# A change to a kernel

A Trainium2 kernel in Tile. Each change is traced through the code before it is run; then its result is given, and at the end why.

## The inputs

From the reference program:

~~~python
kernel_name = 'mk_conv_preact_d2_conv_nchw16_601811'
def setup_inputs(seed: int = 0):
    np.random.seed(seed)
    _w = jnp.asarray
    def _rec_inputs():
        import jax
        import jax.numpy as jnp
        _gk = jax.random.key(seed)
        x = -0.0003929 + 0.9999 * jax.random.normal(jax.random.fold_in(_gk, 1), (16, 16, 256, 256), jnp.float32)
        return x
    x = _rec_inputs()
    def _L0_conv_setup():
        import jax, jax.numpy as jnp
        import numpy as np
        K_SIZE = 3
        PAD = K_SIZE // 2
        def _diag_L(n, k):
            half = k // 2
            d = np.zeros(n, dtype=np.float32)
            d[:half] = 1.0
            d[n - half:] = 1.0
            if 2 * half < k:
                d[half] = 1.0
            return d
        def _circular_pad(w, H, W, k, p):
            w = jnp.roll(jnp.pad(jnp.flip(w, -1), ((0, 0), (0, 0), (0, 0), (0, W - k))), -p, axis=-1)
            w = jnp.roll(jnp.pad(jnp.flip(w, -2), ((0, 0), (0, 0), (0, H - k), (0, 0))), -p, axis=-2)
            return w
        key = jax.random.key(seed)
        kx, kw = jax.random.split(key)
        x = jax.random.normal(kx, (16, 16, 256, 256), dtype=jnp.float32)
        weight = jax.random.normal(kw, (16, 16, 3, 3), dtype=jnp.float32) * (2.0 / (16 * 9)) ** 0.5
        return {'x': x, 'weight': weight}
    _L0_conv_all = _L0_conv_setup()
    _L0_conv_in = {k: v for k, v in _L0_conv_all.items() if k in ('weight', )}
    del _L0_conv_all
    def _L1_conv_setup():
        import jax, jax.numpy as jnp
        import numpy as np
        TWO_PI = 2.0 * np.pi
        def _fftfreq(n, d):
            k = (jnp.arange(n) + n // 2) % n - n // 2
            return k.astype(jnp.float32) / (n * d)
        key = jax.random.key(seed)
        ks = jax.random.split(key, 7)
        B, Cin, Cout, Ny, Nx, M1, M2 = (16, 16, 16, 256, 256, 4, 4)
        scale = 1.0 / (Cin * Cout)
        def crand(k, shape):
            kr, ki = jax.random.split(k)
            return (scale * jax.random.uniform(kr, shape) + 1j * scale * jax.random.uniform(ki, shape)).astype(jnp.complex64)
        x = jax.random.normal(ks[0], (B, Cin, Ny, Nx), dtype=jnp.float32)
        ty = jnp.arange(Ny, dtype=jnp.float32).reshape(1, Ny)
        tx = jnp.arange(Nx, dtype=jnp.float32).reshape(1, Nx)
        weights_pole1 = crand(ks[1], (Cin, Cout, M1))
        weights_pole2 = crand(ks[2], (Cin, Cout, M2))
        weights_residue = crand(ks[3], (Cin, Cout, M1, M2))
        return {'x': x, 'ty': ty, 'tx': tx, 'weights_pole1': weights_pole1, 'weights_pole2': weights_pole2, 'weights_residue': weights_residue}
    _L1_conv_all = _L1_conv_setup()
    _L1_conv_in = {k: v for k, v in _L1_conv_all.items() if k in ('ty', 'tx', 'weights_pole1', 'weights_pole2', 'weights_residue', )}
    del _L1_conv_all
    return {
        "x": x,
        "L0_conv_weight": _L0_conv_in["weight"],
        "L1_conv_ty": _L1_conv_in["ty"],
        "L1_conv_tx": _L1_conv_in["tx"],
        "L1_conv_weights_pole1": _L1_conv_in["weights_pole1"],
        "L1_conv_weights_pole2": _L1_conv_in["weights_pole2"],
        "L1_conv_weights_residue": _L1_conv_in["weights_residue"],
    }
~~~

## The kernel

This version passes the check below. Parts that the changes do not touch are left out, as marked.

~~~python
from contextlib import ExitStack
import numpy as np
import concourse.bass as bass
import concourse.tile as tile
from concourse import mybir
from concourse.masks import make_identity
from concourse._compat import with_exitstack
FP = mybir.dt.float32
AF = mybir.ActivationFunctionType
ALU = mybir.AluOpType
AX = mybir.AxisListType
PSUM = bass.MemoryType.PSUM
DRAM = bass.MemoryType.DRAM
C = 16
N = 256
P = 128
NT = 43
NPAIR = 22
NFY = 129
PAD = 1024
PI = float(np.pi)
@with_exitstack
def conv_then_laplace_kernel(ctx: ExitStack, tc: tile.TileContext, a: dict, out: bass.AP):
    nc = tc.nc
    x = a["x"]
    B = x.shape[0]
    SB = 4 * B
    cp = ctx.enter_context(tc.tile_pool(name="const", bufs=1))
    dp = ctx.enter_context(tc.tile_pool(name="scratch", bufs=1, space=DRAM))
    def const(name, shape, src=None):
        t = cp.tile(shape, FP, name=name, tag=name)
        nc.sync.dma_start(out=t, in_=a[name] if src is None else src)
        return t
    tabs = cp.tile([P, 2, 2, N], FP, name="tabs", tag="tabs")
    nc.sync.dma_start(out=tabs[:, 0], in_=a["tab_cos"].rearrange("(h p) n -> p h n", p=P))
# ... lines 36 to 39 left out
    ident = cp.tile([P, P], FP, name="ident", tag="ident")
    make_identity(nc, ident)
    o2 = cp.tile([P, B, 2, 64], FP, name="o2", tag="o2")
    vD = [dp.tile([N, C, N], FP, name=f"vD{b}", tag=f"vD{b}") for b in range(B)]
    x1D = dp.tile([32, N * B * P + PAD], FP, name="x1D", tag="x1D")
    x1nD = dp.tile([N, B, 32], FP, name="x1nD", tag="x1nD")
    wD = dp.tile([2, P, B, C * N + 64], FP, name="wD", tag="wD")
    cD = dp.tile([P, 2, C, N], FP, name="cD", tag="cD")
    eD = dp.tile([2, P, C, N], FP, name="eD", tag="eD")
    def omega(o, k, d):
        nc.vector.tensor_scalar(o, k, d, 2.0 * PI, ALU.mult, ALU.mult)
    step = cp.tile([P, 2, 2], FP, name="step", tag="step")
    nc.sync.dma_start(out=step[:, 0], in_=a["ty"][:, 0:2].to_broadcast([P, 2]))
    nc.sync.dma_start(out=step[:, 1], in_=a["tx"][:, 0:2].to_broadcast([P, 2]))
    rd = cp.tile([P, 2], FP, name="rd", tag="rd")
    nc.vector.tensor_tensor(rd, step[:, :, 1], step[:, :, 0], ALU.subtract)
    nc.vector.tensor_scalar(rd, rd, float(N), None, ALU.mult)
    nc.vector.reciprocal(rd, rd)
# ... lines 58 to 60 left out
    tp = ptab.enter_context(tc.tile_pool(name="tables", bufs=1))
    vmr = tp.tile([P, 2, B, C], FP, name="vmr", tag="vmr")
    hat = [tp.tile([P, 2, C, P], FP, name=f"hat{j}", tag=f"hat{j}") for j in range(2)]
    coef = [tp.tile([P, C, C, 4, 2], FP, name=f"coef{j}", tag=f"coef{j}") for j in range(2)]
    p1 = ExitStack()
    wp = p1.enter_context(tc.tile_pool(name="conv_w", bufs=1))
    xp = p1.enter_context(tc.tile_pool(name="xt", bufs=2))
    vp = p1.enter_context(tc.tile_pool(name="vt", bufs=2))
    sp = p1.enter_context(tc.tile_pool(name="stats", bufs=2))
    sw = p1.enter_context(tc.tile_pool(name="setup", bufs=1))
    pc = p1.enter_context(tc.tile_pool(name="p_conv", bufs=4, space=PSUM))
    pst = p1.enter_context(tc.tile_pool(name="p_stat", bufs=2, space=PSUM))
    psu = p1.enter_context(tc.tile_pool(name="p_setup", bufs=2, space=PSUM))
    def load1(name, shape):
        t = wp.tile(shape, FP, name=name, tag=name)
        nc.sync.dma_start(out=t, in_=a[name])
        return t
    wband = load1("wband", [P, 3, 96])
    imask = load1("imask", [P, 96])
    g128 = load1("g128", [P, P])
    g96 = load1("g96", [96, 96])
    m16 = load1("m16", [96, C])
    wt1 = load1("wt1", [P, 2, NPAIR, 2])
    wt2 = load1("wt2", [96, 2, NPAIR, 2])
    ones = wp.tile([96, P], FP, name="ones", tag="ones")
    nc.vector.memset(ones, 1.0)
    def sqrt_eps(sd, var, eps, tmp):
        nc.vector.tensor_scalar(var, var, eps, None, ALU.add)
        nc.scalar.activation(sd, var, AF.Sqrt)
        nc.vector.reciprocal(tmp, sd)
        nc.vector.tensor_tensor(tmp, tmp, var, ALU.mult)
        nc.vector.tensor_tensor(sd, sd, tmp, ALU.add)
        nc.vector.tensor_scalar(sd, sd, 0.5, None, ALU.mult)
    def group_sums(st, n, wt, gmat, tag):
        f = st.rearrange("p t (h s) -> p t h s", s=3)
        mean, m2 = f[:, :, :, 1], f[:, :, :, 2]
        tmp = sp.tile([P, NPAIR, 2], FP, name=f"tmp{tag}", tag=f"tmp{tag}")[:n]
        dev = sp.tile([P, NPAIR, 2], FP, name=f"dev{tag}", tag=f"dev{tag}")[:n]
        s = sp.tile([P, 4], FP, name=f"sum{tag}", tag=f"sum{tag}")[:n]
        nc.vector.tensor_tensor(tmp, mean, wt[:, 0], ALU.mult)
        nc.vector.tensor_reduce(s[:, 0:1], tmp, AX.XY, ALU.add)
        ps = pst.tile([P, 32], FP, name="ps_stat", tag="ps_stat")
        nc.tensor.matmul(ps[:n, 0:1], lhsT=gmat, rhs=s[:, 0:1], start=True, stop=True)
        nc.vector.tensor_copy(s[:, 1:2], ps[:n, 0:1])
        nc.vector.tensor_scalar(dev, mean, s[:, 1:2], None, ALU.subtract)
        nc.vector.tensor_tensor(dev, dev, dev, ALU.mult)
        nc.vector.tensor_tensor(dev, dev, wt[:, 0], ALU.mult)
        nc.vector.tensor_tensor(tmp, m2, wt[:, 1], ALU.mult)
        nc.vector.tensor_tensor(tmp, tmp, dev, ALU.add)
        nc.vector.tensor_reduce(s[:, 2:3], tmp, AX.XY, ALU.add)
        return s
    def load_x(b):
        t = xp.tile([P, NT, N + 2], FP, name="xt", tag="xt")
        st = sp.tile([P, NPAIR, 6], FP, name="xst", tag="xst")
        for yi in range(8):
            eng = (nc.sync, nc.gpsimd)[yi % 2]
            t0 = 1 if yi == 0 else 0
            r0 = 6 * t0 - 1 + yi
            rows = slice(16 * yi, 16 * yi + 16)
            eng.dma_start(out=t[rows, t0 : NT - 1, 1 : N + 1], in_=x[b, :, r0 : 6 * 41 + yi : 6, :])
            r = (249 + yi) % N
            eng.dma_start(out=t[rows, NT - 1, 1 : N + 1], in_=x[b, :, r, :])
            if yi == 0:
                eng.dma_start(out=t[rows, 0, 1 : N + 1], in_=x[b, :, N - 1, :])
        for j in range(NPAIR):
            nc.vector.bn_stats(st[:, j, :], t[:, 2 * j : min(2 * j + 2, NT), 1 : N + 1])
        s = group_sums(st, P, wt1, g128, "x")
        ps = pst.tile([P, 32], FP, name="ps_stat", tag="ps_stat")
        nc.tensor.matmul(ps[:, 0:1], lhsT=g128, rhs=s[:, 2:3], start=True, stop=True)
        q = sp.tile([P, 8], FP, name="xq", tag="xq")
        var, sd, tmp, r, nb = (q[:, j : j + 1] for j in range(5))
        nc.vector.tensor_copy(var, ps[:, 0:1])
        sqrt_eps(sd, var, 1e-5, tmp)
        nc.vector.reciprocal(r, sd)
        nc.vector.tensor_scalar(nb, s[:, 1:2], r, -1.0, ALU.mult, ALU.mult)
        wc = sp.tile([P, 96], FP, name="wc", tag="wc")
        nc.vector.scalar_tensor_tensor(wc, imask, sd, wband[:, 1, :], ALU.mult, ALU.add)
        for t0 in range(0, NT, 11):
            ts = slice(t0, min(t0 + 11, NT))
            nc.scalar.activation(
                t[:, ts, 1 : N + 1], t[:, ts, 1 : N + 1], AF.Identity, bias=nb, scale=r
            )
            nc.gpsimd.tensor_copy(t[:, ts, 0:1], t[:, ts, N : N + 1])
            nc.gpsimd.tensor_copy(t[:, ts, N + 1 : N + 2], t[:, ts, 1:2])
        return t, wc, s
    def conv(b, loaded):
        t, wc, s = loaded
        mean = s[0:96, 1:2]
        st = sp.tile([P, NPAIR, 6], FP, name="vst", tag="vst")[:96]
        for t0 in range(0, NT, 8):
            n = min(8, NT - t0)
            vt = vp.tile([96, 8, N], FP, name="vt", tag="vt")
            for j in range(0, n, 2):
                m = min(2, n - j)
                ps = pc.tile([96, 2, N], FP, name="ps_conv", tag="ps_conv")
                for tap in (0, 1, 2):
                    nc.tensor.matmul(
                        ps[:, :m],
                        lhsT=wc if tap == 1 else wband[:, tap, :],
                        rhs=t[:, t0 + j : t0 + j + m, 2 - tap : 2 - tap + N],
                        start=tap == 0,
                        stop=tap == 2,
                    )
                nc.scalar.activation(vt[:, j : j + m], ps[:, :m], AF.Identity, bias=mean)
                nc.vector.bn_stats(st[:, (t0 + j) // 2, :], vt[:, j : j + m])
            if t0 + n < NT:
                n_full = n
            else:
                n_full = n - 1
                last = vD[b][N - 6 : N].rearrange("yo c x -> (yo c) x")
                nc.sync.dma_start(out=last[32:96], in_=vt[32:96, n - 1])
            nc.sync.dma_start(
                out=vD[b][6 * t0 : 6 * (t0 + n_full)].rearrange("(t yo) c x -> (yo c) t x", yo=6),
                in_=vt[:, :n_full],
            )
        return st
    def v_stats(b, st):
        s = group_sums(st, 96, wt2, g96, "v")
        r = sp.tile([96, 2, C], FP, name="vrhs", tag="vrhs")
        nc.vector.tensor_scalar(r[:, 0], m16, s[:, 0:1], None, ALU.mult)
        nc.vector.tensor_scalar(r[:, 1], m16, s[:, 2:3], None, ALU.mult)
        ps = pst.tile([P, 32], FP, name="ps_stat", tag="ps_stat")
        nc.tensor.matmul(ps, lhsT=ones, rhs=r.rearrange("p s c -> p (s c)"), start=True, stop=True)
        q = sp.tile([P, 4, C], FP, name="vq", tag="vq")
        mean, var, sd, tmp = (q[:, j] for j in range(4))
        nc.vector.tensor_copy(q[:, 0:2].rearrange("p s c -> p (s c)"), ps)
        sqrt_eps(sd, var, 1e-5, tmp)
        nc.vector.reciprocal(vmr[:, 0, b], sd)
        nc.vector.tensor_scalar(mean, mean, -1.0, None, ALU.mult)
        nc.vector.tensor_tensor(vmr[:, 1, b], mean, vmr[:, 0, b], ALU.mult)
    def make_hat(side):
        kcol = sw.tile([P, 2], FP, name="s_kcol", tag="s_kcol")
# ... lines 193 to 195 left out
        re = [sw.tile([P, n], FP, name="s_re", tag=f"s_re{h}") for h in range(2)]
        im = [sw.tile([P, n], FP, name="s_im", tag=f"s_im{h}") for h in range(2)]
        for cc in (slice(0, n // 2), slice(n // 2, n)):
            pb = sw.tile([P, n // 2, 2], FP, name="s_pb", tag="s_a")
            nc.sync.dma_start(out=pb, in_=a[f"pole{side + 1}"][cc].partition_broadcast(P))
            for h in range(2):
                w, r = im[h][:, cc], re[h][:, cc]
                den = sw.tile([P, n // 2], FP, name="s_den", tag="s_b")
                nc.vector.tensor_scalar(w, pb[:, :, 1], -1.0, kcol[:, h : h + 1], ALU.mult, ALU.add)
                nc.gpsimd.tensor_tensor(den, w, w, ALU.mult)
                nc.gpsimd.tensor_tensor(r, pb[:, :, 0], pb[:, :, 0], ALU.mult)
                nc.gpsimd.tensor_tensor(den, den, r, ALU.add)
                nc.vector.reciprocal(den, den)
                nc.gpsimd.tensor_tensor(r, pb[:, :, 0], den, ALU.mult)
                nc.vector.scalar_tensor_tensor(w, w, -1.0, den, ALU.mult, ALU.mult)
        neg = [sw.tile([P, n], FP, name="s_neg", tag=("s_a", "s_b")[h]) for h in range(2)]
        for h in range(2):
            nc.gpsimd.tensor_scalar(neg[h], re[h], -1.0, None, ALU.mult)
        hv = hat[side].rearrange("p h i (m r) -> p h (i m) r", r=2)
        for yc in range(2):
            yy = slice(yc * P, yc * P + P)
            for half in range(2):
                cc = slice(half * 512, half * 512 + 512)
                for ri in range(2):
                    ps = psu.tile([P, 512], FP, name="ps_setup", tag="ps_setup")
                    for h in range(2):
                        first, second = ((neg, im), (im, re))[ri]
                        nc.tensor.matmul(
                            ps, lhsT=cosT[:, h, yy], rhs=first[h][:, cc], start=h == 0, stop=False
                        )
                        nc.tensor.matmul(
                            ps, lhsT=sinT[:, h, yy], rhs=second[h][:, cc], start=False, stop=h == 1
                        )
                    nc.scalar.copy(hv[:, yc, cc, ri], ps)
    def make_coef():
        rs = sw.tile([P, C, 4, 2], FP, name="s_rs", tag="s_a")
        nc.sync.dma_start(out=rs, in_=a["res_kq"])
        u = sw.tile([P, 4, C, 4], FP, name="s_u", tag="s_b")
# ... lines 234 to 238 left out
        nc.vector.tensor_scalar(u[:, 3], rr, m1, None, ALU.mult)
        nc.vector.tensor_tensor(u[:, 0], u[:, 0], u[:, 2], ALU.subtract)
        nc.vector.tensor_tensor(u[:, 1], u[:, 1], u[:, 3], ALU.add)
        nc.vector.tensor_scalar(u[:, 2], u[:, 1], -1.0, None, ALU.mult)
        for k in range(C):
# ... lines 244 to 246 left out
    def make_exps(which):
        pl = sw.tile([P, C, 2], FP, name="s_pl", tag="s_pl")
        nc.sync.dma_start(out=pl, in_=a[f"pole_e{which + 1}"])
        t = sw.tile([P, N], FP, name="s_t", tag="s_t")
        nc.sync.dma_start(out=t, in_=a[("ty", "tx")[which]].to_broadcast([P, N]))
        sign, phase, turns = (cols[:, 2 + 3 * which + j : 3 + 3 * which + j] for j in range(3))
        pim = sw.tile([P, C], FP, name="s_pim", tag="s_pim")
        nc.vector.tensor_scalar(pim, pl[:, :, 1], sign, None, ALU.mult)
        for q in range(4):
            th = sw.tile([P, 4, N], FP, name="s_th", tag="s_b")
            rn = sw.tile([P, 4, N], FP, name="s_rn", tag="s_re0")
            ex = sw.tile([P, 4, N], FP, name="s_ex", tag="s_im0")
            for j in range(4):
                i = 4 * q + j
                nc.vector.tensor_scalar(th[:, j], t, pim[:, i : i + 1], None, ALU.mult)
                nc.scalar.activation(ex[:, j], t, AF.Exp, scale=pl[:, i, 0:1])
            nc.vector.tensor_scalar(rn, th, 1.0 / (2 * PI), turns, ALU.mult, ALU.add)
            magic = 1.5 * 2.0**23
            nc.vector.tensor_scalar(rn, rn, magic, None, ALU.add)
            nc.vector.tensor_scalar(rn, rn, magic, None, ALU.subtract)
            c1 = 6.28125
            c2 = float(np.float32(1.93500518798828125e-3))
            c3 = 2 * np.pi - c1 - c2
            for c in (c1, c2, c3):
                nc.vector.scalar_tensor_tensor(th, rn, -float(c), th, ALU.mult, ALU.add)
            nc.vector.tensor_scalar(th, th, phase, 3.1415925, ALU.add, ALU.min)
            nc.vector.tensor_scalar(th, th, -3.1415925, None, ALU.max)
            nc.scalar.activation(th, th, AF.Sin)
            nc.gpsimd.tensor_tensor(th, th, ex, ALU.mult)
            nc.sync.dma_start(out=eD[which][:, 4 * q : 4 * q + 4, :], in_=th)
    def make_c_start():
        pk = sw.tile([P, C, 4, 2], FP, name="s_pk", tag="s_pk")
        rk = sw.tile([P, C, 4, 2], FP, name="s_rk", tag="s_rk")
        nc.sync.dma_start(out=pk, in_=a["pole2_i"])
        nc.sync.dma_start(out=rk, in_=a["res_ip"])
        om = sw.tile([P, N], FP, name="s_om", tag="s_om")
        nc.sync.dma_start(out=om, in_=a["krow"].to_broadcast([P, N]))
        omega(om, om, rd[:, 1:2])
        z = sw.tile([P, 5, C, 4], FP, name="s_z", tag="s_z")
        npi, pr2, sa, sc, tmp = (z[:, j] for j in range(5))
        m0, m1 = cols[:, 0:1], cols[:, 1:2]
        rr, ri = rk[:, :, :, 0], rk[:, :, :, 1]
        nc.vector.tensor_scalar(npi, pk[:, :, :, 1], -1.0, None, ALU.mult)
        nc.vector.tensor_tensor(pr2, pk[:, :, :, 0], pk[:, :, :, 0], ALU.mult)
        nc.vector.tensor_scalar(sa, ri, m0, 0.5, ALU.mult, ALU.mult)
        nc.vector.tensor_scalar(tmp, rr, m1, 0.5, ALU.mult, ALU.mult)
        nc.vector.tensor_tensor(sa, sa, tmp, ALU.subtract)
        nc.vector.tensor_scalar(sc, rr, m0, -0.5, ALU.mult, ALU.mult)
# ... lines 295 to 298 left out
    def make_c(ks, om, npi, pr2, sa, sc):
        for k in ks:
            w = sw.tile([P, 4, N], FP, name="s_w", tag="s_re1")
            den = sw.tile([P, 4, N], FP, name="s_cden", tag="s_im1")
# ... lines 303 to 312 left out
            c = sw.tile([P, 2, N], FP, name="s_c", tag="s_c")
# ... lines 314 to 329 left out
    before = None
# ... lines 331 to 334 left out
        st = conv(b, now)
        if before is not None:
            v_stats(b - 1, before)
        before = st
# ... lines 339 to 342 left out
    p1 = ExitStack()
    kp = p1.enter_context(tc.tile_pool(name="b_const", bufs=1))
    vp = p1.enter_context(tc.tile_pool(name="vy", bufs=3))
    stp = p1.enter_context(tc.tile_pool(name="gather", bufs=3))
    gp = p1.enter_context(tc.tile_pool(name="gs", bufs=3))
    prp = p1.enter_context(tc.tile_pool(name="prod", bufs=1))
    pa = p1.enter_context(tc.tile_pool(name="p_dft", bufs=4, space=PSUM))
    pd = p1.enter_context(tc.tile_pool(name="p_d", bufs=2, space=PSUM))
    po = p1.enter_context(tc.tile_pool(name="p_o2", bufs=2, space=PSUM))
    fy = kp.tile([P, 2, NFY * 2], FP, name="fy", tag="fy")
    nc.sync.dma_start(out=fy, in_=a["fy"].rearrange("(h p) n -> p h n", p=P))
    jmat = kp.tile([P, 3, P], FP, name="jmat", tag="jmat")
    nc.sync.dma_start(out=jmat, in_=a["jmat"])
    for b in range(B):
        gat = [stp.tile([P, NFY, C, 2], FP, name="gat", tag="gat") for _ in range(2)]
        prod = [prp.tile([P, C, P], FP, name=f"prod{j}", tag=f"prod{j}") for j in range(2)]
        for i0 in range(0, C, 4):
            vy = vp.tile([P, 2, 4, N], FP, name="vy", tag="vy")
            for h in range(2):
                nc.sync.dma_start(out=vy[:, h], in_=vD[b][h * P : h * P + P, i0 : i0 + 4, :])
            psd = pd.tile([P, 4, P], FP, name="psd", tag="psd")
            for j in range(4):
# ... lines 365 to 373 left out
                gs = gp.tile([P, 2, P], FP, name="gs", tag="gs")
                for xc in range(2):
                    xx = slice(xc * P, xc * P + P)
                    ps = pa.tile([P, 512], FP, name="ps_dft", tag="ps_dft")
# ... lines 378 to 418 left out
        acc = gp.tile([P, 2, 64], FP, name="acc", tag="acc")
# ... lines 420 to 426 left out
        ps = po.tile([P, 2, 64], FP, name="ps_o2", tag="ps_o2")
# ... lines 428 to 436 left out
    kp = p2.enter_context(tc.tile_pool(name="m_const", bufs=1))
    t1p = p2.enter_context(tc.tile_pool(name="t1", bufs=4))
    t2p = p2.enter_context(tc.tile_pool(name="t2", bufs=2))
    big = p2.enter_context(tc.tile_pool(name="big", bufs=1))
    abp = p2.enter_context(tc.tile_pool(name="ab", bufs=2))
    uvp = p2.enter_context(tc.tile_pool(name="uv", bufs=1))
    trp = p2.enter_context(tc.tile_pool(name="tr", bufs=2))
    wop = p2.enter_context(tc.tile_pool(name="wo", bufs=2))
    px = p2.enter_context(tc.tile_pool(name="p_x", bufs=2, space=PSUM))
    pg = p2.enter_context(tc.tile_pool(name="p_s", bufs=2, space=PSUM))
    pm = p2.enter_context(tc.tile_pool(name="p_mix", bufs=2, space=PSUM))
    pt = p2.enter_context(tc.tile_pool(name="p_tr", bufs=1, space=PSUM))
    pi = p2.enter_context(tc.tile_pool(name="p_inv", bufs=1, space=PSUM))
    ct = kp.tile([P, 2, C, N], FP, name="ct", tag="ct")
    nc.sync.dma_start(out=ct, in_=cD)
    p1i = kp.tile([P, C, 2], FP, name="p1i", tag="p1i")
    nc.sync.dma_start(out=p1i, in_=a["pole1_ip"])
    pimS = kp.tile([P, 2, C], FP, name="pimS", tag="pimS")
    prU = kp.tile([P, 4, C], FP, name="prU", tag="prU")
# ... lines 456 to 462 left out
    abd = big.tile([P, N, SB], FP, name="abd", tag="abd")
    nc.gpsimd.memset(abd, 0.0)
    BQ = min(4, B)
    state = {}
    def forward(g):
        nf = 4 if g < 32 else 1
        m = nf * 32
        for b0 in range(0, B, BQ):
            t1 = t1p.tile([P, 2, BQ, P], FP, name="t1", tag="t1")
            t2 = t2p.tile([P, 2, BQ, P], FP, name="t2", tag="t2")
# ... lines 473 to 484 left out
            for b in range(0, BQ, 2):
                ps = px.tile([P, 2, N], FP, name="ps_x", tag="ps_x")
# ... lines 487 to 506 left out
    def weights(g):
        nf = 4 if g < 32 else 1
        m = nf * 32
        w = uvp.tile([P, 2, 4, C], FP, name="uv_w", tag="uv_w")[:, :, :nf]
        den = uvp.tile([P, 2, 4, C], FP, name="uv_den", tag="uv_den")[:, :, :nf]
        u = uvp.tile([P, 2, 4, C], FP, name="uv_u", tag="uv_u")[:, :, :nf]
        v = uvp.tile([P, 2, 4, C], FP, name="uv_v", tag="uv_v")[:, :, :nf]
        shape = [P, nf, C]
        pr2, pre, pim = (prU[:, j].unsqueeze(1).to_broadcast(shape) for j in range(3))
        for st in range(2):
# ... lines 517 to 529 left out
        uv = uvp.tile([P, C, 2, 2, 4, 2], FP, name="uv", tag="uv")
        for st in range(2):
# ... lines 532 to 539 left out
        sg = big.tile([P, N, 2 * C], FP, name="sg", tag="sg")
        for k in range(C):
            ab = abp.tile([P, 4, 4, C, 2], FP, name="ab", tag="ab")
# ... lines 543 to 557 left out
            ps = pg.tile([P, 2, N], FP, name="ps_s", tag="ps_s")
# ... lines 559 to 573 left out
    def mix(g):
# ... lines 575 to 577 left out
        yt = big.tile([P, P, 2 * C], FP, name="yt", tag="yt")
        if r < 64:
            nc.vector.memset(yt, 0.0)
        for f0 in range(0, P, 16):
            ps = pm.tile([P, 16, 2 * C], FP, name="ps_mix", tag="ps_mix")
# ... lines 583 to 600 left out
    def backward(g):
# ... lines 602 to 604 left out
        for k0 in range(0, C, 4):
            wo = wop.tile([P, 4, N], FP, name="wo", tag="wo")
            for k1 in range(0, 4, 2):
                pst = pt.tile([P, 2, 2, 2, 64], FP, name="ps_tr", tag="ps_tr")
# ... lines 609 to 613 left out
                t1 = trp.tile([P, 2, 2, P], FP, name="tr1", tag="tr1")[:, :, :, : 2 * r]
                t2 = trp.tile([P, 2, 2, P], FP, name="tr2", tag="tr2")[:, :, :, : 2 * r]
# ... lines 616 to 620 left out
                ps = pi.tile([P, 2, N], FP, name="ps_inv", tag="ps_inv")
# ... lines 622 to 633 left out
                if k1:
                    nc.vector.tensor_copy(wo[: 2 * r, k1 : k1 + 2], ps[: 2 * r])
                else:
                    nc.scalar.copy(wo[: 2 * r, k1 : k1 + 2], ps[: 2 * r])
            for ro in range(2):
                s0 = 1 if g == 0 and ro else 0
                if g < 32:
                    dst = wD[ro, 4 * g + s0 : 4 * g + 4]
                elif ro == 0:
                    dst = wD[1, 0:1]
                else:
                    continue
                nc.sync.dma_start(
# ... lines 647 to 659 left out
    kp = p3.enter_context(tc.tile_pool(name="e_const", bufs=1))
    wp = p3.enter_context(tc.tile_pool(name="wl", bufs=3))
    hp = p3.enter_context(tc.tile_pool(name="hl", bufs=3))
    op = p3.enter_context(tc.tile_pool(name="ol", bufs=3))
    ph = p3.enter_context(tc.tile_pool(name="p_h", bufs=3, space=PSUM))
    pf = p3.enter_context(tc.tile_pool(name="p_f", bufs=4, space=PSUM))
    et = kp.tile([P, 2, C, N], FP, name="et", tag="et")
    for j in range(2):
        nc.sync.dma_start(out=et[:, j], in_=eD[j])
    iv = kp.tile([P, 2, N], FP, name="iv", tag="iv")
    nc.sync.dma_start(out=iv, in_=a["iv"])
    for b in range(B):
        for k0 in range(0, C, 4):
            wl = wp.tile([P, 2, 4, N], FP, name="wl", tag="wl")
# ... lines 674 to 678 left out
            vl = wp.tile([P, 2, 4, N], FP, name="vl", tag="vl")
            ol = op.tile([P, 2, 4, N], FP, name="ol", tag="ol")
            for h in range(2):
                nc.gpsimd.dma_start(out=vl[:, h], in_=vD[b][h * P : h * P + P, k0 : k0 + 4, :])
            for j in range(4):
                k = k0 + j
                ps_h = ph.tile([P, N], FP, name="ps_h", tag="ps_h")
                nc.tensor.matmul(
                    ps_h,
                    lhsT=o2[:, b].rearrange("p r m -> p (r m)"),
                    rhs=et[:, 1, k],
                    start=True,
                    stop=True,
                )
                hs = hp.tile([P, N], FP, name="hs", tag="hs")
                nc.scalar.copy(hs, ps_h)
                ps = pf.tile([P, 2, N], FP, name="ps_f", tag="ps_f")
                for h in range(2):
                    zz = slice(h * P, h * P + P)
                    nc.tensor.matmul(ps[:, h], lhsT=iv[:, 0, zz], rhs=wl[:, 0, j], start=True, stop=False)
                    nc.tensor.matmul(ps[:, h], lhsT=iv[:, 1, zz], rhs=wl[:, 1, j], start=False, stop=False)
                    nc.tensor.matmul(ps[:, h], lhsT=et[:, 0, k, zz], rhs=hs, start=False, stop=True)
                nc.vector.tensor_tensor(ol[:, :, j], ps, vl[:, :, j], ALU.add)
            for h in range(2):
                nc.scalar.dma_start(
# ... lines 704 to 707 left out
def _constants():
    c = {}
    f32 = np.float32
    j = np.arange(N)
    th = 2 * np.pi * (np.outer(j, j) % N) / N
    c["tab_cos"], c["tab_sin"] = np.cos(th), np.sin(th)
    for t in (c["tab_cos"], c["tab_sin"]):
        t[np.abs(t) < 1e-12] = 0.0
    c["fy"] = np.stack([c["tab_cos"][:, :NFY], -c["tab_sin"][:, :NFY]], -1).reshape(N, 2 * NFY)
    w = np.where(j[:P] == 0, 1.0, 2.0)[:, None] / N**2
    iv_c, iv_s = w * c["tab_cos"][:P], -w * c["tab_sin"][:P]
    iv_s[0] = c["tab_cos"][P] / N**2
    c["iv"] = np.stack([iv_c, iv_s], 1)
    k = (j + N // 2) % N - N // 2
    c["kcol"] = k.reshape(2, P).T
    c["krow"] = k[None]
    kh = k[:NFY].copy()
    flipped = kh.copy()
    flipped[P] = -flipped[P]
    c["kgrp"] = np.stack([kh, flipped])
    p = np.arange(P)
    c["kmask"] = (p[:, None] // 8 == np.arange(C)[None]).astype(f32)
    cols = np.zeros((P, 16))
    even = p % 2 == 0
    cols[:, 0], cols[:, 1] = even, ~even
    first = p < 64
    cols[:, 2] = np.where(first, 1.0, -1.0)
    cols[:, 3], cols[:, 4] = np.where(first, np.pi / 2, 0), np.where(first, 0.25, 0)
    cols[:, 5] = 1.0
    cols[:, 6], cols[:, 7] = np.where(even, np.pi / 2, 0), np.where(even, 0.25, 0)
    cols[:, 8] = np.where(even, 1.0, -1.0)
    cols[:, 9] = np.where(even, -1.0, 0.0)
    c["cols"] = cols
    yi, ci = p // 16, p % 16
    q = np.arange(96)
    yo, co = q // 16, q % 16
    c["imask"] = (yi[:, None] == yo[None] + 1) & (ci[:, None] == co[None])
    n = 2 * N * N
    c["g128"] = (ci[:, None] // 2 == ci[None] // 2) / n
    c["g96"] = (co[:, None] // 2 == co[None] // 2) / n
    c["m16"] = (co[:, None] // 2 == np.arange(C)[None] // 2) / n
    count = np.where(np.arange(NPAIR) < NPAIR - 1, 256.0, 128.0)
    for name, row in (("wt1", yi - 1), ("wt2", yo)):
        rows = len(row)
        used = np.ones((rows, NPAIR), bool) & ((row >= 0) & (row < 6))[:, None]
        used[:, -1] &= row >= 2
        wt = np.stack([used * count, used * 1.0], 1)
        c[name] = np.repeat(wt[..., None], 2, -1)
    jm = np.zeros((P, 3, P))
    same = p[:, None] // 2 == p[None] // 2
    jm[:, 0] = same & even[None]
    jm[:, 1] = same & ~even[None]
    jm[:, 2] = -jm[:, 1]
    c["jmat"] = jm / N**2
    return {n: np.ascontiguousarray(v, dtype=f32) for n, v in c.items()}
def _laid_out(x, L0_conv_weight, L1_conv_ty, L1_conv_tx, L1_conv_weights_pole1, L1_conv_weights_pole2, L1_conv_weights_residue):
    g = {"x": np.asarray(x), "ty": np.asarray(L1_conv_ty), "tx": np.asarray(L1_conv_tx)}
    w = np.asarray(L0_conv_weight)
    band = np.zeros((8, C, 3, 6, C), w.dtype)
    for yo in range(6):
        for jy in range(3):
            band[yo + 2 - jy, :, :, yo, :] = w[:, :, jy, :].transpose(1, 2, 0)
    g["wband"] = band.reshape(P, 3, 96)
    def pairs(z):
        z = np.ascontiguousarray(z)
        return z.view(np.float32).reshape(z.shape + (2,))
    p1, p2, rs = (
        pairs(np.asarray(z))
        for z in (L1_conv_weights_pole1, L1_conv_weights_pole2, L1_conv_weights_residue)
    )
    g["pole1"], g["pole2"] = p1.reshape(-1, 2), p2.reshape(-1, 2)
    g["res_kq"] = np.repeat(rs.transpose(1, 3, 0, 2, 4).reshape(64, C, 4, 2), 2, 0)
    g["res_ip"] = np.repeat(rs.transpose(0, 2, 1, 3, 4).reshape(64, C, 4, 2), 2, 0)
    g["pole2_i"] = np.repeat(p2, 8, 0)
    g["pole1_ip"] = np.repeat(p1.transpose(0, 2, 1, 3).reshape(64, C, 2), 2, 0)
    e1 = p1.transpose(0, 2, 1, 3).reshape(64, C, 2)
    g["pole_e1"] = np.concatenate([e1, e1], 0)
    g["pole_e2"] = np.repeat(p2.transpose(0, 2, 1, 3).reshape(64, C, 2), 2, 0)
    return {n: np.ascontiguousarray(v) for n, v in g.items()}
def kernel(**inputs):
    import concourse.bacc as bacc
    from concourse.bass_utils import run_bass_kernel_spmd
    nc = bacc.Bacc("TRN2", target_bir_lowering=False, num_devices=1)
    arrays, args = {}, {}
    for name, v in {**_laid_out(**inputs), **_constants()}.items():
        arrays[f"in_{name}"] = v
        args[name] = nc.dram_tensor(f"in_{name}", v.shape, mybir.dt.from_np(v.dtype), kind="ExternalInput").ap()
    out = nc.dram_tensor("out_y", arrays["in_x"].shape, FP, kind="ExternalOutput").ap()
    with tile.TileContext(nc) as tc:
        conv_then_laplace_kernel(tc, args, out)
    r = run_bass_kernel_spmd(nc, [arrays], core_ids=[0])
    return r.results[0]["out_y"]
~~~

## The check

Each version is built for the chip and then run in the instruction-level simulator with its race detector on. The run must end, and the outputs must be finite and agree with the reference within bounds. A version can fail by a data race, a semaphore race, a deadlock, NaN or inf, wrong values, a read of memory that it has not written, or a refusal by the build. The simulator fills memory that was never written with NaN and refuses most reads of bytes that still belong to an earlier tile. Tile gives a tile its slot at its first write; tiles of one tag take their slots in the order in which the code first writes them, while other ready work may be reordered; a deadlock over slots is found when the kernel is built.

## Change 1, to the kernel above

~~~diff
--- before.py
+++ after.py
@@ -14,8 +14,6 @@
 C = 16
 N = 256
 P = 128
-NT = 43
-NPAIR = 22
 NFY = 129
 PAD = 1024
 PI = float(np.pi)
@@ -65,25 +63,27 @@
     p1 = ExitStack()
     wp = p1.enter_context(tc.tile_pool(name="conv_w", bufs=1))
     xp = p1.enter_context(tc.tile_pool(name="xt", bufs=2))
-    vp = p1.enter_context(tc.tile_pool(name="vt", bufs=2))
+    vp = p1.enter_context(tc.tile_pool(name="vt", bufs=3))
     sp = p1.enter_context(tc.tile_pool(name="stats", bufs=2))
     sw = p1.enter_context(tc.tile_pool(name="setup", bufs=1))
-    pc = p1.enter_context(tc.tile_pool(name="p_conv", bufs=4, space=PSUM))
-    pst = p1.enter_context(tc.tile_pool(name="p_stat", bufs=2, space=PSUM))
-    psu = p1.enter_context(tc.tile_pool(name="p_setup", bufs=2, space=PSUM))
+    pc = p1.enter_context(tc.tile_pool(name="p_conv", bufs=6, space=PSUM))
+    pst = p1.enter_context(tc.tile_pool(name="p_stat", bufs=1, space=PSUM))
+    psu = p1.enter_context(tc.tile_pool(name="p_setup", bufs=1, space=PSUM))
     def load1(name, shape):
         t = wp.tile(shape, FP, name=name, tag=name)
         nc.sync.dma_start(out=t, in_=a[name])
         return t
-    wband = load1("wband", [P, 3, 96])
-    imask = load1("imask", [P, 96])
+    wband = load1("wband", [P, 2, 3, 32])
+    imask = load1("imask", [P, 2, 3, 32])
     g128 = load1("g128", [P, P])
-    g96 = load1("g96", [96, 96])
-    m16 = load1("m16", [96, C])
-    wt1 = load1("wt1", [P, 2, NPAIR, 2])
-    wt2 = load1("wt2", [96, 2, NPAIR, 2])
-    ones = wp.tile([96, P], FP, name="ones", tag="ones")
+    m16 = load1("m16", [P, C])
+    ones = wp.tile([P, P], FP, name="ones", tag="ones")
     nc.vector.memset(ones, 1.0)
+    wsum = wp.tile([P, 4, 32], FP, name="wsum", tag="wsum")
+    nc.vector.tensor_reduce(wsum[:, 0], wband.rearrange("p h t m -> p m (h t)"), AX.X, ALU.add)
+    nc.vector.tensor_scalar(wsum[:, 0], wsum[:, 0], 0.25, None, ALU.mult)
+    for c in range(1, 4):
+        nc.vector.tensor_copy(wsum[:, c], wsum[:, 0])
     def sqrt_eps(sd, var, eps, tmp):
         nc.vector.tensor_scalar(var, var, eps, None, ALU.add)
         nc.scalar.activation(sd, var, AF.Sqrt)
@@ -91,94 +91,96 @@
         nc.vector.tensor_tensor(tmp, tmp, var, ALU.mult)
         nc.vector.tensor_tensor(sd, sd, tmp, ALU.add)
         nc.vector.tensor_scalar(sd, sd, 0.5, None, ALU.mult)
-    def group_sums(st, n, wt, gmat, tag):
-        f = st.rearrange("p t (h s) -> p t h s", s=3)
-        mean, m2 = f[:, :, :, 1], f[:, :, :, 2]
-        tmp = sp.tile([P, NPAIR, 2], FP, name=f"tmp{tag}", tag=f"tmp{tag}")[:n]
-        dev = sp.tile([P, NPAIR, 2], FP, name=f"dev{tag}", tag=f"dev{tag}")[:n]
-        s = sp.tile([P, 4], FP, name=f"sum{tag}", tag=f"sum{tag}")[:n]
-        nc.vector.tensor_tensor(tmp, mean, wt[:, 0], ALU.mult)
-        nc.vector.tensor_reduce(s[:, 0:1], tmp, AX.XY, ALU.add)
+    def group_moments(st, tag):
+        s = sp.tile([P, 8], FP, name=f"sum{tag}", tag=f"sum{tag}")
+        nc.vector.bn_aggr(s[:, 0:2], st)
         ps = pst.tile([P, 32], FP, name="ps_stat", tag="ps_stat")
-        nc.tensor.matmul(ps[:n, 0:1], lhsT=gmat, rhs=s[:, 0:1], start=True, stop=True)
-        nc.vector.tensor_copy(s[:, 1:2], ps[:n, 0:1])
-        nc.vector.tensor_scalar(dev, mean, s[:, 1:2], None, ALU.subtract)
-        nc.vector.tensor_tensor(dev, dev, dev, ALU.mult)
-        nc.vector.tensor_tensor(dev, dev, wt[:, 0], ALU.mult)
-        nc.vector.tensor_tensor(tmp, m2, wt[:, 1], ALU.mult)
-        nc.vector.tensor_tensor(tmp, tmp, dev, ALU.add)
-        nc.vector.tensor_reduce(s[:, 2:3], tmp, AX.XY, ALU.add)
+        nc.tensor.matmul(ps[:, 0:1], lhsT=g128, rhs=s[:, 0:1], start=True, stop=True)
+        nc.vector.tensor_copy(s[:, 2:3], ps[:, 0:1])
+        nc.vector.tensor_tensor(s[:, 3:4], s[:, 0:1], s[:, 2:3], ALU.subtract)
+        nc.vector.scalar_tensor_tensor(
+            s[:, 4:5], s[:, 3:4], s[:, 3:4], s[:, 1:2], ALU.mult, ALU.add
+        )
         return s
     def load_x(b):
-        t = xp.tile([P, NT, N + 2], FP, name="xt", tag="xt")
-        st = sp.tile([P, NPAIR, 6], FP, name="xst", tag="xst")
-        for yi in range(8):
-            eng = (nc.sync, nc.gpsimd)[yi % 2]
-            t0 = 1 if yi == 0 else 0
-            r0 = 6 * t0 - 1 + yi
-            rows = slice(16 * yi, 16 * yi + 16)
-            eng.dma_start(out=t[rows, t0 : NT - 1, 1 : N + 1], in_=x[b, :, r0 : 6 * 41 + yi : 6, :])
-            r = (249 + yi) % N
-            eng.dma_start(out=t[rows, NT - 1, 1 : N + 1], in_=x[b, :, r, :])
-            if yi == 0:
-                eng.dma_start(out=t[rows, 0, 1 : N + 1], in_=x[b, :, N - 1, :])
-        for j in range(NPAIR):
-            nc.vector.bn_stats(st[:, j, :], t[:, 2 * j : min(2 * j + 2, NT), 1 : N + 1])
-        s = group_sums(st, P, wt1, g128, "x")
+        t = xp.tile([P, 33, N + 2], FP, name="xt", tag="xt")
+        nc.sync.dma_start(out=t[:, 0:17], in_=x[b][:, 0:17])
+        nc.sync.dma_start(out=t[:, 17:33], in_=x[b][:, 17:33])
+        st = sp.tile([P, C, 6], FP, name="xst", tag="xst")
+        for j in range(C):
+            nc.vector.bn_stats(st[:, j, :], t[:, 2 * j : 2 * j + 2, 1 : N + 1])
+        s = group_moments(st, "x")
         ps = pst.tile([P, 32], FP, name="ps_stat", tag="ps_stat")
-        nc.tensor.matmul(ps[:, 0:1], lhsT=g128, rhs=s[:, 2:3], start=True, stop=True)
+        nc.tensor.matmul(ps[:, 0:1], lhsT=g128, rhs=s[:, 4:5], start=True, stop=True)
         q = sp.tile([P, 8], FP, name="xq", tag="xq")
-        var, sd, tmp, r, nb = (q[:, j : j + 1] for j in range(5))
+        var, sd, tmp, r, nb, bias = (q[:, j : j + 1] for j in range(6))
         nc.vector.tensor_copy(var, ps[:, 0:1])
         sqrt_eps(sd, var, 1e-5, tmp)
         nc.vector.reciprocal(r, sd)
-        nc.vector.tensor_scalar(nb, s[:, 1:2], r, -1.0, ALU.mult, ALU.mult)
-        wc = sp.tile([P, 96], FP, name="wc", tag="wc")
-        nc.vector.scalar_tensor_tensor(wc, imask, sd, wband[:, 1, :], ALU.mult, ALU.add)
-        for t0 in range(0, NT, 11):
-            ts = slice(t0, min(t0 + 11, NT))
-            nc.scalar.activation(
-                t[:, ts, 1 : N + 1], t[:, ts, 1 : N + 1], AF.Identity, bias=nb, scale=r
-            )
-            nc.gpsimd.tensor_copy(t[:, ts, 0:1], t[:, ts, N : N + 1])
-            nc.gpsimd.tensor_copy(t[:, ts, N + 1 : N + 2], t[:, ts, 1:2])
-        return t, wc, s
+        nc.vector.tensor_scalar(nb, s[:, 2:3], r, -1.0, ALU.mult, ALU.mult)
+        wc = sp.tile([P, 2, 3, 32], FP, name="wc", tag="wc")
+        nc.vector.scalar_tensor_tensor(
+            wc.rearrange("p h t m -> p (h t m)"),
+            wband.rearrange("p h t m -> p (h t m)"),
+            r,
+            imask.rearrange("p h t m -> p (h t m)"),
+            ALU.mult,
+            ALU.add,
+        )
+        ps = pst.tile([P, 32], FP, name="ps_stat", tag="ps_stat")
+        nc.tensor.matmul(
+            ps[:, 0:1], lhsT=wsum.rearrange("p c m -> p (c m)"), rhs=nb, start=True, stop=True
+        )
+        nc.vector.tensor_copy(bias, ps[:, 0:1])
+        return t, wc, bias
     def conv(b, loaded):
-        t, wc, s = loaded
-        mean = s[0:96, 1:2]
-        st = sp.tile([P, NPAIR, 6], FP, name="vst", tag="vst")[:96]
-        for t0 in range(0, NT, 8):
-            n = min(8, NT - t0)
-            vt = vp.tile([96, 8, N], FP, name="vt", tag="vt")
-            for j in range(0, n, 2):
-                m = min(2, n - j)
-                ps = pc.tile([96, 2, N], FP, name="ps_conv", tag="ps_conv")
-                for tap in (0, 1, 2):
+        t, wc, bias = loaded
+        st = sp.tile([P, 16, 6], FP, name="vst", tag="vst")
+        vts, acc = {}, {}
+        for step in range(4 * 6 + 3):
+            for c in range(4):
+                for r in range(4):
+                    at = step if r < 2 else step - 3
+                    if not 0 <= at < 24:
+                        continue
+                    u, n = at // 6, at % 6
+                    phase, tap = n // 3, n % 3
+                    if n == 0 and c == 0:
+                        acc[r] = pc.tile([P, 2, N], FP, name="ps_conv", tag="ps_conv")
+                    q = 8 * u + c + phase
+                    rows = slice(32 * r, 32 * r + 32)
                     nc.tensor.matmul(
-                        ps[:, :m],
-                        lhsT=wc if tap == 1 else wband[:, tap, :],
-                        rhs=t[:, t0 + j : t0 + j + m, 2 - tap : 2 - tap + N],
-                        start=tap == 0,
-                        stop=tap == 2,
+                        acc[r][32 * c : 32 * c + 32],
+                        lhsT=wc[rows, phase, tap],
+                        rhs=t[rows, q : q + 5 : 4, 2 - tap : 2 - tap + N],
+                        start=n == 0,
+                        stop=n == 5,
                     )
-                nc.scalar.activation(vt[:, j : j + m], ps[:, :m], AF.Identity, bias=mean)
-                nc.vector.bn_stats(st[:, (t0 + j) // 2, :], vt[:, j : j + m])
-            if t0 + n < NT:
-                n_full = n
-            else:
-                n_full = n - 1
-                last = vD[b][N - 6 : N].rearrange("yo c x -> (yo c) x")
-                nc.sync.dma_start(out=last[32:96], in_=vt[32:96, n - 1])
-            nc.sync.dma_start(
-                out=vD[b][6 * t0 : 6 * (t0 + n_full)].rearrange("(t yo) c x -> (yo c) t x", yo=6),
-                in_=vt[:, :n_full],
-            )
+            for r in range(4):
+                at = step if r < 2 else step - 3
+                if not 0 <= at < 24 or at % 6 != 5:
+                    continue
+                u = at // 6
+                if r == 0:
+                    vts[u] = vp.tile([P, 4, 2, N], FP, name="vt", tag="vt")
+                vt = vts[u]
+                nc.scalar.activation(vt[:, r], acc[r], AF.Identity, bias=bias)
+                nc.vector.bn_stats(st[:, 4 * u + r, :], vt[:, r])
+                if r % 2:
+                    y = 64 * (r - 1) + 16 * u
+                    for h in range(2):
+                        for tt in range(2):
+                            y0 = y + 64 * h + 8 * tt
+                            nc.gpsimd.dma_start(
+                                out=vD[b][y0 : y0 + 8].rearrange("y c x -> (y c) x"),
+                                in_=vt[:, r - 1 + h, tt],
+                            )
         return st
     def v_stats(b, st):
-        s = group_sums(st, 96, wt2, g96, "v")
-        r = sp.tile([96, 2, C], FP, name="vrhs", tag="vrhs")
+        s = group_moments(st, "v")
+        r = sp.tile([P, 2, C], FP, name="vrhs", tag="vrhs")
         nc.vector.tensor_scalar(r[:, 0], m16, s[:, 0:1], None, ALU.mult)
-        nc.vector.tensor_scalar(r[:, 1], m16, s[:, 2:3], None, ALU.mult)
+        nc.vector.tensor_scalar(r[:, 1], m16, s[:, 4:5], None, ALU.mult)
         ps = pst.tile([P, 32], FP, name="ps_stat", tag="ps_stat")
         nc.tensor.matmul(ps, lhsT=ones, rhs=r.rearrange("p s c -> p (s c)"), start=True, stop=True)
         q = sp.tile([P, 4, C], FP, name="vq", tag="vq")
@@ -738,21 +740,14 @@
     cols[:, 8] = np.where(even, 1.0, -1.0)
     cols[:, 9] = np.where(even, -1.0, 0.0)
     c["cols"] = cols
-    yi, ci = p // 16, p % 16
-    q = np.arange(96)
-    yo, co = q // 16, q % 16
-    c["imask"] = (yi[:, None] == yo[None] + 1) & (ci[:, None] == co[None])
-    n = 2 * N * N
-    c["g128"] = (ci[:, None] // 2 == ci[None] // 2) / n
-    c["g96"] = (co[:, None] // 2 == co[None] // 2) / n
-    c["m16"] = (co[:, None] // 2 == np.arange(C)[None] // 2) / n
-    count = np.where(np.arange(NPAIR) < NPAIR - 1, 256.0, 128.0)
-    for name, row in (("wt1", yi - 1), ("wt2", yo)):
-        rows = len(row)
-        used = np.ones((rows, NPAIR), bool) & ((row >= 0) & (row < 6))[:, None]
-        used[:, -1] &= row >= 2
-        wt = np.stack([used * count, used * 1.0], 1)
-        c[name] = np.repeat(wt[..., None], 2, -1)
+    ci = p % 16
+    im = np.zeros((4, 2, C, 2, 3, 2, C))
+    for yo in range(2):
+        im[:, 1 - yo, np.arange(C), yo, 1, yo, np.arange(C)] = 1.0
+    c["imask"] = im.reshape(P, 2, 3, 32)
+    same_group = ci[:, None] // 2 == ci[None] // 2
+    c["g128"] = same_group / 16.0
+    c["m16"] = (ci[:, None] // 2 == np.arange(C)[None] // 2) / 16.0
     jm = np.zeros((P, 3, P))
     same = p[:, None] // 2 == p[None] // 2
     jm[:, 0] = same & even[None]
@@ -761,13 +756,20 @@
     c["jmat"] = jm / N**2
     return {n: np.ascontiguousarray(v, dtype=f32) for n, v in c.items()}
 def _laid_out(x, L0_conv_weight, L1_conv_ty, L1_conv_tx, L1_conv_weights_pole1, L1_conv_weights_pole2, L1_conv_weights_residue):
-    g = {"x": np.asarray(x), "ty": np.asarray(L1_conv_ty), "tx": np.asarray(L1_conv_tx)}
+    g = {"ty": np.asarray(L1_conv_ty), "tx": np.asarray(L1_conv_tx)}
+    x = np.asarray(x)
+    xp = np.concatenate([x[..., -1:], x, x[..., :1]], -1)
+    rows = 64 * np.arange(4)[:, None, None] + 2 * np.arange(33) - 1 + np.arange(2)[:, None]
+    g["x"] = xp[:, :, rows % N].transpose(0, 2, 3, 1, 4, 5).reshape(-1, P, 33, N + 2)
     w = np.asarray(L0_conv_weight)
-    band = np.zeros((8, C, 3, 6, C), w.dtype)
-    for yo in range(6):
-        for jy in range(3):
-            band[yo + 2 - jy, :, :, yo, :] = w[:, :, jy, :].transpose(1, 2, 0)
-    g["wband"] = band.reshape(P, 3, 96)
+    band = np.zeros((4, 2, C, 2, 3, 2, C), w.dtype)
+    for j in range(2):
+        for phase in range(2):
+            for yo in range(2):
+                dy = j - 1 - yo + 2 * phase
+                if abs(dy) <= 1:
+                    band[:, j, :, phase, :, yo, :] = w[:, :, 1 - dy, :].transpose(1, 2, 0)
+    g["wband"] = band.reshape(P, 2, 3, 32)
     def pairs(z):
         z = np.ascontiguousarray(z)
         return z.view(np.float32).reshape(z.shape + (2,))
@@ -792,7 +794,7 @@
     for name, v in {**_laid_out(**inputs), **_constants()}.items():
         arrays[f"in_{name}"] = v
         args[name] = nc.dram_tensor(f"in_{name}", v.shape, mybir.dt.from_np(v.dtype), kind="ExternalInput").ap()
-    out = nc.dram_tensor("out_y", arrays["in_x"].shape, FP, kind="ExternalOutput").ap()
+    out = nc.dram_tensor("out_y", (arrays["in_x"].shape[0], C, N, N), FP, kind="ExternalOutput").ap()
     with tile.TileContext(nc) as tc:
         conv_then_laplace_kernel(tc, args, out)
     r = run_bass_kernel_spmd(nc, [arrays], core_ids=[0])
~~~

### Trace

**Step 1. The diff, hunk by hunk.**
- `NT` and `NPAIR` are removed.
- Pools: `vt` goes from 2 to 3 bufs, `p_conv` from 4 to 6, `p_stat` from 2 to 1, and `p_setup` from 2 to 1.
- Constants: `wband` and `imask` become `[P, 2, 3, 32]`, `m16` and `ones` get 128 rows, `g96`, `wt1` and `wt2` go, and `wsum` is new.
- `group_sums` becomes `group_moments`, which uses `bn_aggr` and an `[P, 8]` tile.
- `load_x`: `xt` is `[P, 33, N + 2]`, filled by two DMAs. The in-place normalisation goes, and `wc` and a `bias` column take its place.
- `conv`: matmuls of 32x32 over row groups `r` and column groups `c`, with a new evacuation and new stores to `vD`.
- `v_stats`: column 4 replaces column 2, on 128 rows.
- Host side: new `imask`, `g128`, `m16`, `x` layout and band, and an explicit output shape.

**Step 2. Space.** PSUM takes 6 + 1 + 1 = 8 banks. One `ps_conv` is 2*256*4 = 2048 bytes, one bank exactly. In SBUF, `xt` falls from 2*44376 to 2*34056 bytes, while `vt` grows from 2*8192 to 3*8192. The small tables add about 1 KiB. The total shrinks.

**Step 3. Does the input layout match what `conv` indexes?** `rows` broadcasts (4,1,1), (33,) and (2,1) to (4,2,33). After the transpose, partition = 32r + 16j + ci and the image row is 64r + 2q - 1 + j, mod 256. Columns are x[255], x[0..255], x[0], so tile column 0 and column 257 are the circular halo. `x[b]` is `[128, 33, 258]`, and slices 0:17 and 17:33 fill all of `t`. `x.shape[0]` is still 16. No byte of `t` is left unwritten.

**Step 4. Band and mask.** `dy = j - 1 - yo + 2 * phase`. For yo=0, the pairs (j, phase) (0,0), (1,0), (0,1) give -1, 0, 1, and (1,1) gives 2, which is dropped. For yo=1, (1,0), (0,1), (1,1) give -1, 0, 1, and (0,0) gives -2, dropped. The old band had yi = yo + 2 - jy, hence dy = 1 - jy, and `w[:, :, 1 - dy, :]` agrees. The left side of the assignment has shape (4,C,3,C), and (C,3,C) broadcasts into it. The mask sets j = 1 - yo, phase = yo, tap 1: both cases have dy = 0 and the centre tap. Correct.

**Step 5. Is the folded normalisation the same function?** The old form was conv(xn) + sd*xn + mean, which equals conv(xn) + x. The new `wc = wband * r + imask` gives conv(r*x) + x, and the bias must add the weight sum times nb = -mean*r. `wsum` sums six (h, t) entries; strides 96 and 32 with count 3 merge, so `(h t)` is a legal view. Each row group holds a copy, so 128 partitions sum four copies, scaled by 0.25. Copies over c put the value at 32c + 16yo + co. Circular padding makes this bias constant everywhere, borders included.

**Step 6. Statistics.** For x, j = 0..15 covers q = 0..31, rows 64r-1 to 64r+62, each image row once mod 256. q = 32 is left out, rightly. Each `bn_stats` sees 512 elements. `bn_aggr` yields the partition mean and variance. A group has 8 partitions times 2 channels = 16, matching `same_group / 16.0`. Column 4 is d*d + var, by the operand order (in0, scalar, in1) that the old `wc` line also used. The second matmul averages it. For v, 16 entries `4 * u + r` of 512 over 8 partitions give 65536 per channel, and `m16` divides by 16. Columns 0 to 4 are all written before being read, and each DVE operand starts at partition 0.

**Step 7. The matmul loop by hand.** Step 0: r = 0,1 have at=0, u=0, n=0. At c=0 each gets its tile and is immediately written. q = 0, slice 0:5:4 takes 0 and 4. Step 3: r=2,3 start with n=0 while r=0,1 are at n=3, phase 1, q = c + 1. Step 8: r=2,3 finish u=0. Last step 26: at=23, u=3, n=5, c=3 gives q = 24+3+1 = 28, slice 28:33:4 takes 28 and 32, the last valid index. Output `[32, 2, 256]` matches rhs `[32, 2, 256]`. All operands begin at 0, 32, 64 or 96, which the Trainium skill's TensorE page lists as tile positions.

**Step 8. Do different row tiles meet in one bank?** The skill's PSUM page says that row tiles writing one bank together collide. Here `acc[r]` receives only row group r, so live accumulators lie in different banks. At reuse, a slot passes to another r only after the ACT read of the old tile, and that read depends on the old tile's matmuls. A later matmul of the new tile is queued behind the one that waited. The collision is closed by `acc[r] = pc.tile(...)`.

**Step 9. Do the four `start=n == 0` matmuls of one bank clear each other?** `acc[r][32 * c : 32 * c + 32]` is exactly quadrant c. The zero region is bank times written quadrants, so c=1 does not clear c=0. Each quadrant has one start and five additions.

**Step 10. Slots and deadlock.** At most four accumulators are open, against six slots. At step 6 the old r=0,1 were read in the step 5 evacuation loop before the names are rebound. `vt` u=0 is first written at step 5 and finished at step 8; u=1 begins at step 11. `ps_stat` with one buffer: each of the three uses in `load_x` ends with its `tensor_copy` before the next first write. `ps_setup` in `make_hat` is written by four matmuls and then copied out, so one buffer only serialises. Other users of `psu`, if any, are in left-out lines. `bias` lives in `xq`, two buffers, with the same lifetime as `wc` and `xt`. The lookahead lines 331 to 334 are left out but unchanged.

**Step 11. Stores.** Output row is 64r + 16u + 8tt + 2c + yo. For r=1, y = 16u and h picks group 0 or 1; for r=3, y = 128 + 16u and groups 2, 3. Rows y0..y0+7 flattened as `(y c)` give partition 16(2c+yo)+co, the layout of `vt`. The stores cover 4*4*2*8 = 256 rows. The later `vD` reads are on other queues, but Tile tracks the DRAM tile and puts the waits there.

**Step 12. Names.** `step` and `r` in `conv` are local and shadow nothing it needs. No printed line still uses `NT`, `g96`, `wt1` or `wt2`. The output shape is (16, 16, 256, 256), as before.

**Step 13. Weighing.** No fault was found. The riskiest access is the packed 32x32 accumulation with rotating banks; one tile per row group from `acc[r] = pc.tile(...)` and the quadrant slice close it. What remains is builder handling of the tile positions, most of all at 96. The forecast is that the version passes.

Verdict before the run: it passes the check (chance of passing: 86 in 100).

### Result

The version passed the check.

## Why change 1 passed

A near version read memory that it had not written, or went out of bounds:

~~~text
RuntimeError: Attempt to read data for sbuf tensor vst_240 (id: 35) accessed memory that's partially uninitialized
~~~

From that version to this one:

~~~diff
--- before.py
+++ after.py
@@ -136,5 +136,5 @@
     def conv(b, loaded):
         t, wc, bias = loaded
-        st = sp.tile([P, 32, 6], FP, name="vst", tag="vst")
+        st = sp.tile([P, 16, 6], FP, name="vst", tag="vst")
         vts, acc = {}, {}
         for step in range(4 * 6 + 3):
~~~

`group_moments` hands the whole tile to one instruction: `nc.vector.bn_aggr(s[:, 0:2], st)`. Every entry of `st` must therefore have been written.

In `conv` the only writer is `nc.vector.bn_stats(st[:, 4 * u + r, :], vt[:, r])`. With u = 0..3 and r = 0..3 it fills entries 0 to 15, each once, on all 128 partitions. `st = sp.tile([P, 16, 6], FP, name="vst", tag="vst")` has exactly those 16. They cover 16*512 = 8192 values per partition, and 8 partitions make the 65536 of a channel.

The near version differs only in `[P, 32, 6]`. Entries 16 to 31 had no writer, yet `bn_aggr` reads them. The message names `vst_240` as "partially uninitialized", which fits that read. It does not name the instruction, but `group_moments(st, "v")` holds the only printed read of this tile.

The deciding rule is the check's refusal to read unwritten memory; the counts come from the code. On a chip, the extra entries would likely bring stale bytes into the mean and variance (not run).

The x side is sized the same way: `[P, C, 6]` with `for j in range(C)` writes 16 of 16.

The trace in hindsight. Step 6 decided it: it counted 16 entries `4 * u + r` of 512 elements over 8 partitions, 65536 per channel, though it never set that count against the shape of `vst`.

Step 2 is false in "The small tables add about 1 KiB". The constants change by -384 (`wband`), +384 (`imask`), -384 (`g96`), -704 (`wt1`, `wt2`) and +512 (`wsum`), which is -576 bytes per partition. The small tiles of the `stats` pool shrink too. The conclusion that the total shrinks stands.

Step 11 is false in "The later `vD` reads are on other queues". The new stores use `nc.gpsimd.dma_start`, and the last phase loads `vl` from `vD[b]` with `nc.gpsimd.dma_start` as well; only the `vy` loads, on `nc.sync`, use another queue. The waits that Tile places on the DRAM tile order the reads in either case, so the conclusion stands.

Step 10 left other users of `psu` and lines 331 to 334 open. The pass settles that the build found no slot deadlock and accepted the tile positions, 96 included. Bank behaviour on a chip rests on the PSUM page and is not run.

To carry over. When a change re-tiles a loop that fills a statistics tile and one `bn_aggr` reads the whole tile, list the indices written over all trips and compare them with the tile's declared entry count.
